# A change to a kernel

A Trainium2 kernel in raw Bass. Each change is traced through the code before it is run; then its result is given, and at the end why.

## The inputs

From the reference program:

~~~python
kernel_name = 'mk_xattn_ffn_d4_seqx_r4_c5ddf2'
~~~

The reference program's inputs, by name, type and shape:

~~~text
x: float32 [8, 256, 256]
ctx_768: float32 [8, 256, 192]
L0_xattn_Wv: float32 [128, 256]
L0_xattn_bv: float32 [128]
L0_xattn_Wt: float32 [128, 192]
L0_xattn_bt: float32 [128]
L0_ffn_shared_up: float32 [2, 128, 256]
L0_ffn_shared_down: float32 [2, 256, 128]
L0_ffn_routed_up: float32 [16, 128, 256]
L0_ffn_routed_down: float32 [16, 256, 128]
L0_ffn_router_w: float32 [16, 256]
L1_xattn_Wq: float32 [256, 1024]
L1_xattn_Wk: float32 [192, 1024]
L1_xattn_Wv: float32 [192, 1024]
L1_xattn_Wo: float32 [1024, 256]
L1_xattn_bo: float32 [256]
L1_ffn_w_gate: float32 [1024, 256]
L1_ffn_w_up: float32 [1024, 256]
L1_ffn_w_down: float32 [256, 1024]
L2_xattn_Wq: float32 [256, 512]
L2_xattn_Wk: float32 [192, 512]
L2_xattn_Wv: float32 [192, 512]
L2_xattn_Wo: float32 [512, 256]
L2_xattn_bo: float32 [256]
L2_ffn_Wv: float32 [256, 256]
L2_ffn_bv: float32 [256]
L2_ffn_Wg: float32 [8, 256]
L2_ffn_bg: float32 [8]
L2_ffn_Wp: float32 [8, 8, 256]
L2_ffn_alpha: float32 []
L2_ffn_g_r: float32 [8]
L2_ffn_b_r: float32 [8]
L2_ffn_g_c: float32 [8]
L2_ffn_b_c: float32 [8]
L2_ffn_W1: float32 [8, 32, 256]
L2_ffn_b1: float32 [8, 32]
L2_ffn_W2: float32 [8, 256, 32]
L2_ffn_b2: float32 [8, 256]
L3_xattn_W_d2v: float32 [256, 192]
L3_xattn_b_d2v: float32 [256]
L3_xattn_W_img: float32 [256, 256]
L3_xattn_b_img: float32 [256]
L3_xattn_W_txt: float32 [256, 256]
L3_xattn_b_txt: float32 [256]
L3_xattn_W_att0: float32 [128, 256]
L3_xattn_b_att0: float32 [128]
L3_xattn_W_att1: float32 [128, 256]
L3_xattn_b_att1: float32 [128]
L3_xattn_W_f1: float32 [1024, 512]
L3_xattn_b_f1: float32 [1024]
L3_xattn_W_f2: float32 [256, 1024]
L3_xattn_b_f2: float32 [256]
L3_ffn_Wr: float32 [256, 8]
L3_ffn_br: float32 [8]
L3_ffn_W1: float32 [8, 256, 1024]
L3_ffn_b1: float32 [8, 1024]
L3_ffn_W2: float32 [8, 1024, 256]
L3_ffn_b2: float32 [8, 256]
~~~

## The kernel

This version passes the check below. Parts that the changes do not touch are left out, as marked.

~~~python
import concourse.bass as bass
from concourse import mybir
from concourse.alu_op_type import AluOpType as ALU
from contextlib import ExitStack
F32 = mybir.dt.float32
BF16 = mybir.dt.bfloat16
F32R = mybir.dt.float32r
I32 = mybir.dt.int32
ACT = mybir.ActivationFunctionType
AX = mybir.AxisListType.X
ds = bass.ds
P = 128
# ... lines 13 to 93 left out
def finish(K):
    stored = K.sem("stored")
    with K.nc.Block() as block:
        @block.sync
        def _(sp):
            sp.dma_start(K.a["out"].rearrange("b (h p) d -> p (b h) d", p=P), K.X[:]).then_inc(stored, 16)
            sp.wait_ge(stored, 16)
def layernorm(K, name, load=None, quant=None, keep=None):
    nc, X, XT = K.nc, K.X, K.XT
    with ExitStack() as ctx:
        def sb(n, shape, dt=F32):
            return ctx.enter_context(nc.sbuf_tensor(f"{name}_{n}", shape, dt))
# ... lines 106 to 180 left out
                        for k in range(KD):
                            act.wait_ge(t_done, KD * g + k + 1)
                            act.activation(XQT[:, k, ds(g * CH, CH)], K.bank[k][:, 0:CH // 2].bitcast(BF16), ACT.Copy).then_inc(t_read, 1)
            @block.tensor
            def _(pe):
                src, ident = (xq, K.identb) if quant else (xn, K.ident)
                with pe.Fori(0, NT // G) as g:
                    if quant:
                        pe.wait_ge(q_ready, g + 1)
                    else:
                        pe.wait_ge(xn_ready, G * (g + 1))
                    pe.wait_ge(t_read, KD * g)
                    for k in range(KD):
                        out = K.bank[k][:, 0:CH // 2].bitcast(BF16) if quant else K.bank[k][:]
                        for j in range(G):
                            last = pe.transpose(out[:, j * P:(j + 1) * P], src[:, j, k * P:(k + 1) * P], ident[:])
                        last.then_inc(t_done, 1)
TERNARY = [("L1_ffn_w_gateT", D, 1024), ("L1_ffn_w_upT", D, 1024), ("L1_ffn_w_downT", 1024, D),
           ("L3_xattn_W_d2vT", DC, D), ("L3_xattn_W_imgT", D, D), ("L3_xattn_W_txtT", D, D),
           ("L3_xattn_W_att0T", D, P), ("L3_xattn_W_att1T", D, P), ("L3_xattn_W_f1T", 2 * D, 1024), ("L3_xattn_W_f2T", 1024, D)]
TERNARY_AT = [sum(-(-rows // P) * cols for _, rows, cols in TERNARY[:i]) for i in range(len(TERNARY) + 1)]
class TernaryWeights:
    GROUPS = [(0, 2), (2, 8), (8, 10)]
    OWN = 8
    def __init__(self, K, ctx):
        nc, n = K.nc, TERNARY_AT[-1]
        self.K = K
        self.w = ctx.enter_context(nc.sbuf_tensor("tern_w", [P, n], F32))
        self.below, self.q = (ctx.enter_context(nc.sbuf_tensor("tern_" + x, [P, n], BF16)) for x in ("below", "q"))
        self.sums, self.thr = (ctx.enter_context(nc.sbuf_tensor("tern_" + x, [P, w], F32)) for x, w in (("sums", len(TERNARY)), ("thr", 2 * len(TERNARY))))
        self.loaded = [K.sem(f"tern_loaded{i}") for i in range(len(TERNARY))]
        self.zeroed, self.summed, self.total, self.thr_ok, self.below_ok, self.q_ok, self.stored = (
            K.sem("tern_" + x) for x in ("zeroed", "summed", "total", "thr", "below", "q", "stored"))
    def part(self, t, i):
        return t[:, TERNARY_AT[i]:TERNARY_AT[i + 1]]
    def zero_missing_rows(self, dve):
        for i, (_, rows, cols) in enumerate(TERNARY):
            if rows % P:
                dve.memset(self.w[rows % P:P, TERNARY_AT[i + 1] - cols:TERNARY_AT[i + 1]], 0.0).then_inc(self.zeroed, 1)
    def load(self, sp):
        for i, (name, rows, cols) in enumerate(TERNARY):
            load_rows(sp, self.part(self.w, i).rearrange("p (k n) -> p k n", n=cols), self.K.a[name], self.loaded[i])
    def sum(self, act, g):
        for i in range(*self.GROUPS[g]):
            rows = TERNARY[i][1]
            act.wait_ge(self.loaded[i], 16 * (1 + (rows % P > 0)))
            if rows % P:
                act.wait_ge(self.zeroed, 1)
            act.activation(self.part(self.below, i), self.part(self.w, i), ACT.Abs, accum_out=self.sums[:, i:i + 1]).then_inc(self.summed, 1)
    def spread(self, pe, g):
        a, b = self.GROUPS[g]
        pe.wait_ge(self.summed, b)
        pe.matmul(self.K.bank[6][:, a:b], self.K.ones[:], self.sums[:, a:b], start=True, stop=True).then_inc(self.total, 1)
    def scales(self, dve, g):
        K, o = self.K, self.K.dve_order
        dve.wait_ge(self.total, g + 1)
        span = range(*self.GROUPS[g])
        for i in span:
            count = TERNARY[i][1] * TERNARY[i][2]
            o.mark(dve.tensor_scalar(K.wscale[:, i:i + 1], K.bank[6][:, i:i + 1], 1.0 / count, 1e-5, ALU.mult, ALU.max))
        o.wait(dve)
        a, b = self.GROUPS[g]
        n = len(TERNARY)
        dve.tensor_scalar(self.thr[:, a:b], K.wscale[:, a:b], 0.5, None, ALU.mult).then_inc(self.thr_ok, 1)
        dve.tensor_scalar(self.thr[:, n + a:n + b], K.wscale[:, a:b], -0.5, None, ALU.mult).then_inc(self.thr_ok, 1)
    def compare_low(self, eng, i, g):
        eng.wait_ge(self.thr_ok, 2 * (g + 1))
        n = len(TERNARY)
        return eng.tensor_scalar(self.part(self.below, i), self.part(self.w, i), self.thr[:, n + i:n + i + 1], None, ALU.is_lt)
    def low(self, pool, g):
        for i in range(*self.GROUPS[g]):
            if i != self.OWN:
                self.compare_low(pool, i, g).then_inc(self.below_ok, 1)
    def high(self, dve, g):
        o = self.K.dve_order
        for i in range(*self.GROUPS[g]):
            if i == self.OWN:
                o.step(dve, self.compare_low(dve, i, g))
            else:
                dve.wait_ge(self.below_ok, i + 1 - (i > self.OWN))
# ... lines 261 to 271 stand in the diff
    HV = 128
    with ExitStack() as ctx:
        def sb(n, shape, dt=F32):
            return ctx.enter_context(nc.sbuf_tensor("l0x_" + n, shape, dt))
        wv, wt, bv, bt = sb("wv", [P, KD, HV]), sb("wt", [P, 2, HV]), sb("bv", [P, 1]), sb("bt", [P, 1])
        vT, tT, sq = sb("vT", [P, CH]), sb("tT", [P, CH]), sb("sq", [P, 2, CH])
        norm, rn, lim, cos = sb("norm", [P, 2 * TPC]), sb("rn", [P, 2 * TPC]), sb("lim", [P, TPC, S]), sb("cos", [P, TPC, S])
        loaded = K.sem("l0x_loaded")
        def load(sp):
            load_rows(sp, wv, a["L0_xattn_WvT"], loaded)
            load_rows(sp, wt, a["L0_xattn_WtT"], loaded)
            sp.dma_start(bv[:], a["L0_xattn_bv"].rearrange("(p a) -> p a", a=1)).then_inc(loaded, 16)
            sp.dma_start(bt[:], a["L0_xattn_bt"].rearrange("(p a) -> p a", a=1)).then_inc(loaded, 16)
            ternary.load(sp)
            sp.wait_ge(loaded, 80)
        ternary = TernaryWeights(K, ctx)
        with nc.Block() as block:
            @block.vector
            def _(dve):
                ternary.zero_missing_rows(dve)
        layernorm(K, "ln0x", load)
        proj, sides, norms, roots, recips, dots, added = (
            K.sem("l0x_" + n) for n in ("proj", "sides", "norms", "roots", "recips", "dots", "added"))
        assert len(ternary.GROUPS) == NC - 1
        with nc.Block() as block:
            @block.tensor
            def _(pe):
                for c in range(NC):
                    if c:
                        pe.wait_ge(sides, 4 * c)
                    for k in range(KD):
                        pe.matmul(bank[0][:], wv[:, k, :], XT[:, k, ds(c * CH, CH)], start=k == 0, stop=k == 1)
                    pe.matmul(bank[1][:], wt[:, 0, :], CT[:, 0, ds(c * CH, CH)], start=True, stop=False)
                    pe.matmul(bank[1][:], wt[0:HALF_C, 1, :], CT[0:HALF_C, 1, ds(c * CH, CH)], start=False,
                              stop=True).then_inc(proj, 1)
                    pe.wait_ge(sides, 4 * c + 4)
                    for s in range(2):
                        for j in range(TPC):
                            n = s * TPC + j
                            last = pe.matmul(bank[2][:, n:n + 1], sq[:, s, j * P:(j + 1) * P], K.ones[:, 0:1], start=True, stop=True)
                    last.then_inc(norms, 1)
                    pe.wait_ge(recips, c + 1)
                    if c:
                        pe.wait_ge(added, TPC * c)
                    for j in range(TPC):
                        pe.matmul(bank[3][:, j * P:(j + 1) * P], rn[:, TPC + j:TPC + j + 1].to_broadcast([P, P]),
                                  K.ident[:], start=True, stop=True)
                    for j in range(TPC):
                        b, i = j // 2, j % 2
                        last = pe.matmul(bank[4 + b][:, i * S:(i + 1) * S], vT[:, j * P:(j + 1) * P],
                                         tT[:, b * S:(b + 1) * S], start=True, stop=True)
                    last.then_inc(dots, 1)
                    if c < NC - 1:
                        ternary.spread(pe, c)
            @block.scalar
            def _(act):
                ternary.sum(act, 0)
                for c in range(NC):
                    act.wait_ge(proj, c + 1)
                    if c:
                        act.wait_ge(dots, c)
                    act.activation(sq[:, 0, :], bank[0][:], ACT.Square, bias=bv[:]).then_inc(sides, 1)
                    act.activation(sq[:, 1, :], bank[1][:], ACT.Square, bias=bt[:]).then_inc(sides, 1)
                    act.activation(vT[:], bank[0][:], ACT.Identity, bias=bv[:]).then_inc(sides, 1)
                    act.activation(tT[:], bank[1][:], ACT.Identity, bias=bt[:]).then_inc(sides, 1)
                    act.wait_ge(norms, c + 1)
                    act.activation(norm[:], bank[2][:, 0:2 * TPC], ACT.Sqrt).then_inc(roots, 1)
                    if c < NC - 2:
                        ternary.sum(act, c + 1)
            @block.vector
            def _(dve):
                o = K.dve_order
                for c in range(NC):
                    dve.wait_ge(roots, c + 1)
                    dve.reciprocal(rn[:], norm[:]).then_inc(recips, 1)
                    dve.wait_ge(dots, c + 1)
                    for j in range(TPC):
                        b = j // 2
                        o.mark(dve.tensor_scalar(lim[:, j, :], bank[3][:, b * S:(b + 1) * S], rn[:, j:j + 1],
                                                 1.0 / COS_EPS, ALU.mult, ALU.min))
                    o.wait(dve)
                    for j in range(TPC):
                        b, i = j // 2, j % 2
                        o.mark(dve.tensor_tensor(cos[:, j, :], bank[4 + b][:, i * S:(i + 1) * S], lim[:, j, :], ALU.mult))
                    o.wait(dve)
                    for j in range(TPC):
                        xt = X[:, ds(c * TPC + j, 1), :]
# ... lines 359 to 366 stand in the diff
                    ternary.low(pool, g)
            @block.sync
            def _(sp):
                ternary.store(sp)
def select_top(K, dve, o, vals, top, rep, mask, E, k):
    n = vals.shape[1]
    o.mark(dve.memset(K.carry[:], 0.0))
    for t in range(n):
        o.mark(dve.max(top[:, t, :], vals[:, t, :]))
    o.wait(dve)
    o.step(dve, dve.memset(top[:, :, k:8], NEG))
    o.mark(dve.memset(K.carry[:], 0.0))
    for t in range(n):
        o.mark(dve.match_replace(out=rep[:, t, :], in_to_replace=top[:, t, :], in_values=vals[:, t, :], imm_value=2 * NEG))
    o.wait(dve)
    o.step(dve, dve.tensor_tensor(mask, vals[:, :, 0:E], rep[:, :, 0:E], ALU.is_gt))
def router(K, name, E, k, w, bias, gates, mask, over_all, split=None):
    nc, XT, bank = K.nc, K.XT, K.bank
    with ExitStack() as ctx:
        def sb(n, shape, dt=F32):
            return ctx.enter_context(nc.sbuf_tensor(f"{name}_{n}", shape, dt))
        W = E + 8 - k
        lg, vals, top, rep = sb("lg", [P, NT, E]), sb("vals", [P, NT, W]), sb("top", [P, NT, 8]), sb("rep", [P, NT, W])
        ex, mx, sm = sb("ex", [P, NT, E]), sb("mx", [P, NT, 1]), sb("sm", [P, NT, 1])
        if mask is None:
            mask = sb("mask", [P, NT, E])[:]
        logits, sh, xp, hi = (K.sem(f"{name}_{n}") for n in ("logits", "shifted", "exp", "hi"))
        with nc.Block() as block:
            @block.tensor
            def _(pe):
                for t in range(NT):
                    for kk in range(KD):
                        last = pe.matmul(bank[0][:, t * E:(t + 1) * E], XT[:, kk, t * P:(t + 1) * P], w[:, kk, :], start=kk == 0, stop=kk == 1)
                last.then_inc(logits, 1)
            @block.scalar
            def _(act):
                if split:
                    for kk in range(KD):
                        act.activation(split[0][:, kk, :], XT[:, kk, :], ACT.Copy).then_inc(hi, 1)
                act.wait_ge(sh, 1)
                act.activation(ex[:], ex[:], ACT.Exp).then_inc(xp, 1)
            if split:
                @block.gpsimd
                def _(pool):
                    for kk in range(KD):
                        pool.wait_ge(hi, kk + 1)
                        pool.tensor_tensor(split[1][:, kk, :], XT[:, kk, :], split[0][:, kk, :].bitcast(F32), ALU.subtract)
            @block.vector
            def _(dve):
                o = K.dve_order
                every = [P, NT, E]
                o.mark(dve.memset(vals[:, :, E:W], NEG))
                dve.wait_ge(logits, 1)
                raw = bank[0][:, 0:NT * E].rearrange("p (t e) -> p t e", e=E)
                if bias is None:
                    o.step(dve, dve.tensor_copy(lg[:], raw))
                else:
                    o.step(dve, dve.tensor_tensor(lg[:], raw, bias.unsqueeze(1).to_broadcast(every), ALU.add))
                o.step(dve, dve.tensor_reduce(mx[:], lg[:], AX, ALU.max))
                dve.tensor_tensor(ex[:], lg[:], mx[:].to_broadcast(every), ALU.subtract).then_inc(sh, 1)
                if over_all:
                    dve.wait_ge(xp, 1)
                    o.step(dve, dve.tensor_reduce(sm[:], ex[:], AX, ALU.add))
                    o.step(dve, dve.reciprocal(sm[:], sm[:]))
                    o.step(dve, dve.tensor_tensor(vals[:, :, 0:E], ex[:], sm[:].to_broadcast(every), ALU.mult))
                    select_top(K, dve, o, vals, top, rep, mask, E, k)
                    dve.tensor_tensor(gates, vals[:, :, 0:E], mask, ALU.mult)
                else:
                    o.step(dve, dve.tensor_copy(vals[:, :, 0:E], lg[:]))
                    select_top(K, dve, o, vals, top, rep, mask, E, k)
                    dve.wait_ge(xp, 1)
                    o.step(dve, dve.tensor_tensor(ex[:], ex[:], mask, ALU.mult))
                    o.step(dve, dve.tensor_reduce(sm[:], ex[:], AX, ALU.add))
                    o.step(dve, dve.reciprocal(sm[:], sm[:]))
                    dve.tensor_tensor(gates, ex[:], sm[:].to_broadcast(every), ALU.mult)
def small_experts(K, name, E, XH, XL, up, down, gates):
    nc, X, bank = K.nc, K.X, K.bank
    YB = bank[4:8]
    with ExitStack() as ctx:
        def sb(n, shape, dt=F32):
            return ctx.enter_context(nc.sbuf_tensor(f"{name}_{n}", shape, dt))
# ... lines 448 to 593 left out
def cross_attention(K, name, H, wq_d, wk_d, wv_d, wo_d, bo_d):
# ... lines 595 to 601 left out
    with ExitStack() as ctx:
        def sb(n, shape, dt=F32):
            return ctx.enter_context(nc.sbuf_tensor(f"{name}_{n}", shape, dt))
# ... lines 605 to 854 left out
def l1_ffn(K):
# ... lines 856 to 858 left out
    with ExitStack() as ctx:
        def sb(n, shape, dt=F32):
            return ctx.enter_context(nc.sbuf_tensor("l1f_" + n, shape, dt))
# ... lines 862 to 968 left out
def l2_ffn(K):
# ... lines 970 to 974 left out
    with ExitStack() as ctx:
        def sb(n, shape, dt=F32):
            return ctx.enter_context(nc.sbuf_tensor("l2f_" + n, shape, dt))
# ... lines 978 to 1101 left out
def global_quant(K, name, items, maxima=None, inverse=None):
# ... lines 1103 to 1105 left out
    with ExitStack() as ctx:
        def sb(n, shape, dt=F32):
            return ctx.enter_context(nc.sbuf_tensor(f"{name}_{n}", shape, dt))
# ... lines 1109 to 1196 left out
def shared_key_attention(K, name, F, kv, area):
# ... lines 1198 to 1201 left out
    with ExitStack() as ctx:
        def sb(n, shape, dt=F32):
            return ctx.enter_context(nc.sbuf_tensor(f"{name}_{n}", shape, dt))
# ... lines 1205 to 1448 left out
def place_tokens(K, name, mask, gates, slot, gate, tile_expert):
# ... lines 1450 to 1452 left out
    with ExitStack() as ctx:
        def sb(n, shape, dt=F32):
            return ctx.enter_context(nc.sbuf_tensor(f"{name}_{n}", shape, dt))
        before, ones, chosen = sb("before", [P, P], BF16), sb("ones", [P, P], BF16), sb("chosen", [P, NT, E], BF16)
# ... lines 1457 to 1648 left out
def l3_ffn(K):
# ... lines 1650 to 1652 left out
    with ExitStack() as ctx:
        def sb(n, shape, dt=F32):
            return ctx.enter_context(nc.sbuf_tensor("l3f_" + n, shape, dt))
# ... lines 1656 to 1702 left out
def build(nc, a, first=0, last=7):
    with ExitStack() as ctx:
        K = Shared()
        K.nc, K.a = nc, a
        K.sem = lambda n: ctx.enter_context(nc.semaphore(n))
        def sb(n, shape, dt=F32):
            return ctx.enter_context(nc.sbuf_tensor(n, shape, dt))
# ... lines 1710 to 1769 left out
~~~

## The check

Each version is built for the chip and then run in the instruction-level simulator with its race detector on. The run must end, and the outputs must be finite and agree with the reference within bounds. A version can fail by a data race, a semaphore race, a deadlock, NaN or inf, wrong values, a read of memory that it has not written, or a refusal by the build. The simulator fills memory that was never written with NaN and refuses most reads of bytes that still belong to an earlier tile. The race detector takes semaphore waits and drains, with what follows from them, as order. Queue order serves between TensorE's matmuls and transposes, except in the row-tile case below; on another engine it does not order a compute instruction's write after an earlier compute instruction's read, whatever the distance. It also counts as data races, when nothing orders them, two engines on one PSUM bank and 32-partition quadrant, reads included; two matmuls from different row tiles of one tiling mode into one bank and quadrant; and two Pool instructions in which different Q7 cores both read or both write the same 16 partitions, the cores being counted from each operand's start partition. A wait on an engine's compute instruction covers its earlier compute instructions. Most reads of SBUF or PSUM bytes last written under another tensor's name are refused, padding included.

## Change 1, to the kernel above

~~~diff
--- before.py
+++ after.py
@@ -261,11 +261,12 @@
             dve.scalar_tensor_tensor(self.part(self.q, i), self.part(self.w, i), self.thr[:, i:i + 1], self.part(self.below, i),
                                      ALU.is_gt, ALU.subtract).then_inc(self.q_ok, 1)
     def store(self, sp):
-        for a, b in self.GROUPS:
+        pieces = [(0, 2), (2, 8), (8, 9), (9, 10)]
+        for a, b in pieces:
             sp.wait_ge(self.q_ok, b)
             w = slice(TERNARY_AT[a], TERNARY_AT[b])
             sp.dma_start(self.K.qweights[:, w], self.q[:, w]).then_inc(self.stored, 16)
-        sp.wait_ge(self.stored, 16 * len(self.GROUPS))
+        sp.wait_ge(self.stored, 16 * len(pieces))
 @stage
 def l0_cosine(K):
     nc, a, X, XT, CT, bank = K.nc, K.a, K.X, K.XT, K.CT, K.bank
@@ -359,8 +360,6 @@
                         dve.tensor_tensor(xt, xt, cos[:, j:j + 1, :], ALU.add).then_inc(added, 1)
                     if c < NC - 1:
                         ternary.scales(dve, c)
-                    if c:
-                        ternary.high(dve, c - 1)
             @block.gpsimd
             def _(pool):
                 for g in range(NC - 1):
~~~

### Trace

1. Hunks in order.
 - `store`, loop: `for a, b in self.GROUPS` becomes `for a, b in pieces`, with `pieces = [(0, 2), (2, 8), (8, 9), (9, 10)]`. It touches semaphores `q_ok` and `stored`, buffer `q` and DRAM `qweights`.
 - `store`, last wait: `16 * len(self.GROUPS)` becomes `16 * len(pieces)`, so 48 becomes 64.
 - `l0_cosine`, vector block: `if c:` and `ternary.high(dve, c - 1)` are removed. That touches `below`, `w`, `thr`, `q`, `below_ok`, `thr_ok`, `dve_order` and `q_ok`.

2. Column ranges of the pieces. The old groups are (0,2), (2,8), (8,10). The new list splits the last into (8,9) and (9,10). Slices run from `TERNARY_AT[a]` to `TERNARY_AT[b]`, so they are contiguous, disjoint and cover 0 to 10. Source and destination use the same `w`, so the shapes match.

3. Count on `stored`. Four DMAs each add 16, giving 64, and the last wait asks for 64. The Trainium skill's DMA page says that only the full count shows that all the data has landed; intermediate values are not used here, so sharing one semaphore is harmless. This wait is satisfiable, provided that all four DMAs issue.

4. Do the DMAs issue? The waits are `sp.wait_ge(self.q_ok, b)` with b = 2, 8, 9, 10. The printed increment is in `high`: `ALU.is_gt, ALU.subtract).then_inc(self.q_ok, 1)`, one per weight. Before the change, `assert len(ternary.GROUPS) == NC - 1` gives NC = 4, and the vector loop ran thus:
 - c = 0: no `high`, `q_ok` 0.
 - c = 1: `high(dve, 0)`, i = 0, 1, `q_ok` 2.
 - c = 2: `high(dve, 1)`, i = 2 to 7, `q_ok` 8.
 - c = 3: `high(dve, 2)`, i = 8, 9, `q_ok` 10.
 So the pass reached 10, and the split (8,9) would have been met at i = 8.

5. After the change, could another call of `high` remain? The instance is `ternary = TernaryWeights(K, ctx)`, local to `l0_cosine`, and that function's body is completely printed once the diff's lines are placed. Its engine calls are: tensor `ternary.spread`, scalar `ternary.sum`, vector `ternary.scales`, gpsimd `ternary.low`, sync `ternary.load` and `ternary.store`, and `zero_missing_rows`. None of these invokes `high`. `scales` increments `thr_ok`, `low` increments `below_ok`, `sum` increments `summed`, `spread` increments `total`. `q_ok` therefore has no increment left.

6. First trip of `store`: (a, b) = (0, 2), wait for `q_ok` ≥ 2, value 0. No engine in the block can raise it. The sync engine stops at its first instruction of this block, before any DMA to `qweights`, and the block cannot end.

7. Could an earlier fault appear on the other engines? The removed block held `dve.wait_ge(self.below_ok, ...)` and, for weight 8 only, `o.step`. Its waits ordered reads of `below` after the Pool compares; those reads are gone too. At c = 1, does the vector engine's rewrite of `cos` lose an order after the `tensor_tensor` into `xt`? PE waits `added` ≥ TPC * c before the `dots` increment, and the vector engine waits `dots` ≥ c + 1 before rewriting `lim` and `cos`. That chain does not use `high`, so it stands.

8. Bank 6: PE writes columns 2 to 7 in `spread(pe, 1)` after `recips` ≥ 2. That increment comes from the `reciprocal` at c = 1, queued after `scales(dve, 0)`, and a wait on an engine's compute instruction covers its earlier compute instructions. No PSUM conflict arises. `bank[6]` columns 8 and 9 follow likewise with `recips` ≥ 3.

9. Pool compares: `compare_low` waits `thr_ok` ≥ 2 * (g + 1), and thresholds follow `total`, which follows `summed`, so ScalarE's writes into `below` are finished first. Pool then needs nothing from `high` and runs out its loop. PE, ScalarE and VectorE also finish their four trips.

10. Weighing: `q` is never written, but no instruction reads it, because the sync wait in front of the first DMA is never met. The unwritten read thus stays unreached, and the stall is certain on every schedule. No new race precedes it. The forecast is a hang at `sp.wait_ge(self.q_ok, 2)`.

Verdict before the run: it deadlocks (chance of passing: 2 in 100).

### Result

The version deadlocked.

~~~text
DeadlockException: Deadlock detected!
simulate(): machine quiescent with 5 timeline(s) still parked — deadlock:
  The program has branches, so an instruction said to be still to come may never run.
  Core 0: SP is stuck at I-645 (DMACopy, kernel.py:268): tern_q (Sem123) is 0 and must be >= 2. Nothing found on this core adds to it under that name.
  Core 0: PE is stuck at I-661 (EventSemaphore, just after kernel.py:322): barrier_Pool_Activation_PE_DVE_SP_release (Sem97) is 0 and must be >= 1. PL I-668 (EventSemaphore, just before kernel.py:57) would add 4, but comes 1 instruction after I-667, where PL is stuck; 41 more instructions would add to it.
  Core 0: PL is stuck at I-667 (EventSemaphore, just before kernel.py:57): barrier_Pool_Activation_PE_DVE_SP_gather (Sem96) is 3 and must be >= 4. SP I-664 (Drain, just after kernel.py:268) would add 1, but comes 5 instructions after I-645, where SP is stuck; 164 more instructions would add to it.
  Core 0: DVE is stuck at I-663 (EventSemaphore, just after kernel.py:360): barrier_Pool_Activation_PE_DVE_SP_release (Sem97) is 0 and must be >= 1. PL I-668 (EventSemaphore, just before kernel.py:57) would add 4, but comes 1 instruction after I-667, where PL is stuck; 41 more instructions would add to it.
  Core 0: ACT is stuck at I-659 (EventSemaphore, just after kernel.py:339): barrier_Pool_Activation_PE_DVE_SP_release (Sem97) is 0 and must be >= 1. PL I-668 (EventSemaphore, just before kernel.py:57) would add 4, but comes 1 instruction after I-667, where PL is stuck; 41 more instructions would add to it.
~~~

## Trying a fix

Steps 5 and 6 found this: SP is parked at kernel.py:268 with `tern_q` at 0, needing 2, because the removed `ternary.high(dve, c - 1)` was its only source. The other four engines wait at the block-end barrier. The repair must restore that guarded call and can keep the pieces.

~~~diff
--- before.py
+++ after.py
@@ -361,4 +361,6 @@
                     if c < NC - 1:
                         ternary.scales(dve, c)
+                    if c:
+                        ternary.high(dve, c - 1)
             @block.gpsimd
             def _(pool):
~~~

The three calls raise `q_ok` to 2, 8 and 10, passing through 9 after weight 8, so all four piece waits are met. Each follows the vector writes to its columns of `q`. The slices are disjoint, and four increments of 16 meet the final wait for 64. Restoring the call in its old place adds no buffer and keeps the order of the version that passed. The small remaining risk lies in the extra DMA. Chance of passing: 97 in 100.

The patched version passed the check.

The pass confirms that the restored calls supply `q_ok` for all four pieces; the patched version was not run on a chip. The patch cures the fault, since `q` is computed again before each store. It gives up the removal in the vector loop, a part of the change, and keeps the finer store. The calls went back to their old place. The printed code shows no second place to mend.

## Why change 1 failed

The deciding rule is that a wait for a count can end only if enough increments to its semaphore remain in the program. It comes from the code and the message. Before the change, the guarded call `ternary.high(dve, c - 1)` in the vector loop protected `store`, because it both wrote `q` and raised `q_ok`. A chip would hang too: the Trainium skill's page on debugging hangs names unsatisfiable semaphore waits as a cause (not run).

The trace in hindsight. The forecast was right. Steps 4 to 6 decided it: they counted what `high` supplied, found no caller left and placed the stall at the first wait of `store`. The message confirms this and shows the other engines parked only at the block's barrier, as step 9 expected. The total of 64 in step 3 holds, and the patched version, which keeps the four pieces, settles the doubt about the split. The search in step 5 is borne out by "Nothing found on this core adds to it". No race was reported before the stall, which agrees with steps 7 and 8.

To carry over. When a change removes a call from one engine's loop, list the semaphores raised inside the called method and check that every remaining wait on them, here the one in `store`, still has enough increments.
